# Routed-expert loop: separate score tiles, earlier row gathers, and re-based semaphore counts across Pool, ACT, DVE and PE

A Trainium2 kernel in raw Bass, reviewed for correctness before it was run.

## The reference

~~~python
import numpy as np
import jax
import jax.numpy as jnp
def _softmax(x, axis=-1):
    return jax.nn.softmax(x, axis=axis)
def _gelu(x):
    return jax.nn.gelu(x, approximate=True)
def _silu(x):
    return jax.nn.silu(x)
def _sigmoid(x):
    return jax.nn.sigmoid(x)
def _layernorm(x, axis=-1, eps=1e-05):
    m = jnp.mean(x, axis=axis, keepdims=True)
    v = jnp.var(x, axis=axis, keepdims=True)
    return (x - m) / jnp.sqrt(v + eps)
def _scatter_add(tgt, idx, src, axis=0):
    return tgt.at[idx].add(src)
def _segment_sum(src, seg, n):
    return jax.ops.segment_sum(src, seg, n)
kernel_name = 'mk_vit_tower_d1_tok_img768_r4_1c338b'
def setup_inputs(seed: int=0):
    np.random.seed(seed)
    _w = jnp.asarray
    def _rec_inputs():
        import jax
        import jax.numpy as jnp
        _rk = jax.random.key(seed)
        x = -0.00016672 + 0.999947 * jax.random.normal(jax.random.fold_in(_rk, 1), (32, 3, 96, 96), jnp.float32)
        return x
    x = _rec_inputs()
    def _L0_tok_setup():
        import jax, jax.numpy as jnp
        import numpy as np
        EPS = 1e-05
        PH = PW = 16
        def _layernorm(x, w, b):
            mu = jnp.mean(x, axis=-1, keepdims=True)
            var = jnp.mean(jnp.square(x - mu), axis=-1, keepdims=True)
            return (x - mu) * jax.lax.rsqrt(var + EPS) * w + b
        key = jax.random.key(seed)
        ks = jax.random.split(key, 4)
        B, C, H, Wimg = (64, 3, 96, 96)
        D = 192
        pd = PH * PW * C
        seq = H // PH * (Wimg // PW)
        return {'x': jax.random.normal(ks[0], (B, C, H, Wimg), dtype=jnp.float32), 'ln1_w': jnp.ones((pd,), jnp.float32), 'ln1_b': jnp.zeros((pd,), jnp.float32), 'W': jax.random.normal(ks[1], (pd, D), dtype=jnp.float32) * (1.0 / np.sqrt(pd)), 'b': jnp.zeros((D,), jnp.float32), 'ln2_w': jnp.ones((D,), jnp.float32), 'ln2_b': jnp.zeros((D,), jnp.float32), 'cls': jax.random.normal(ks[2], (1, D), dtype=jnp.float32), 'pos': jnp.zeros((seq + 1, D), jnp.float32)}
    _L0_tok_all = _L0_tok_setup()
    _L0_tok_in = {k: v for k, v in _L0_tok_all.items() if k in ('ln1_w', 'ln1_b', 'W', 'b', 'ln2_w', 'ln2_b', 'cls', 'pos')}
    del _L0_tok_all
    def _L0_attn_setup():
        import jax, jax.numpy as jnp
        import numpy as np
        BATCH, L, D, N = (8, 512, 192, 64)
        key = jax.random.key(seed)
        k_u, k_ar, k_ai, k_b, k_c, k_d = jax.random.split(key, 6)
        u = jax.random.normal(k_u, (BATCH, L, D), dtype=jnp.float32)
        A_re = -(0.5 + jax.random.uniform(k_ar, (D, N), dtype=jnp.float32))
        A_im = jax.random.normal(k_ai, (D, N), dtype=jnp.float32)
        B_mat = jax.random.normal(k_b, (D, N), dtype=jnp.float32)
        C_mat = jax.random.normal(k_c, (D, N), dtype=jnp.float32)
        delta = 0.001 + 0.1 * jax.random.uniform(k_d, (D,), dtype=jnp.float32)
        return {'u': u, 'A_re': A_re, 'A_im': A_im, 'B_mat': B_mat, 'C_mat': C_mat, 'delta': delta}
    _L0_attn_all = _L0_attn_setup()
    _L0_attn_in = {k: v for k, v in _L0_attn_all.items() if k in ('A_re', 'A_im', 'B_mat', 'C_mat', 'delta')}
    del _L0_attn_all
    def _L0_ffn_setup():
        import math
        import jax, jax.numpy as jnp
        import numpy as np
        B, L, D = (8, 1024, 192)
        E = 16
        TOP_K = 2
        F_EXP = 4 * D
        F_SH = F_EXP * 2 // 4
        key = jax.random.key(seed)
        ks = jax.random.split(key, 8)
        s = lambda fan_in: 1.0 / math.sqrt(fan_in)
        return {'hidden_states': jax.random.normal(ks[0], (B, L, D), jnp.float32), 'gate_weight': jax.random.uniform(ks[1], (E, D), jnp.float32, -s(D), s(D)), 'Wg': jax.random.uniform(ks[2], (E, F_EXP, D), jnp.float32, -s(D), s(D)), 'Wu': jax.random.uniform(ks[3], (E, F_EXP, D), jnp.float32, -s(D), s(D)), 'Wd': jax.random.uniform(ks[4], (E, D, F_EXP), jnp.float32, -s(F_EXP), s(F_EXP)), 'Ws_g': jax.random.uniform(ks[5], (F_SH, D), jnp.float32, -s(D), s(D)), 'Ws_u': jax.random.uniform(ks[6], (F_SH, D), jnp.float32, -s(D), s(D)), 'Ws_d': jax.random.uniform(ks[7], (D, F_SH), jnp.float32, -s(F_SH), s(F_SH))}
    _L0_ffn_all = _L0_ffn_setup()
    _L0_ffn_in = {k: v for k, v in _L0_ffn_all.items() if k in ('gate_weight', 'Wg', 'Wu', 'Wd', 'Ws_g', 'Ws_u', 'Ws_d')}
    del _L0_ffn_all
    return {'x': x, 'L0_tok_ln1_w': _L0_tok_in['ln1_w'], 'L0_tok_ln1_b': _L0_tok_in['ln1_b'], 'L0_tok_W': _L0_tok_in['W'], 'L0_tok_b': _L0_tok_in['b'], 'L0_tok_ln2_w': _L0_tok_in['ln2_w'], 'L0_tok_ln2_b': _L0_tok_in['ln2_b'], 'L0_tok_cls': _L0_tok_in['cls'], 'L0_tok_pos': _L0_tok_in['pos'], 'L0_attn_A_re': _L0_attn_in['A_re'], 'L0_attn_A_im': _L0_attn_in['A_im'], 'L0_attn_B_mat': _L0_attn_in['B_mat'], 'L0_attn_C_mat': _L0_attn_in['C_mat'], 'L0_attn_delta': _L0_attn_in['delta'], 'L0_ffn_gate_weight': _L0_ffn_in['gate_weight'], 'L0_ffn_Wg': _L0_ffn_in['Wg'], 'L0_ffn_Wu': _L0_ffn_in['Wu'], 'L0_ffn_Wd': _L0_ffn_in['Wd'], 'L0_ffn_Ws_g': _L0_ffn_in['Ws_g'], 'L0_ffn_Ws_u': _L0_ffn_in['Ws_u'], 'L0_ffn_Ws_d': _L0_ffn_in['Ws_d']}
def reference(x, L0_tok_ln1_w, L0_tok_ln1_b, L0_tok_W, L0_tok_b, L0_tok_ln2_w, L0_tok_ln2_b, L0_tok_cls, L0_tok_pos, L0_attn_A_re, L0_attn_A_im, L0_attn_B_mat, L0_attn_C_mat, L0_attn_delta, L0_ffn_gate_weight, L0_ffn_Wg, L0_ffn_Wu, L0_ffn_Wd, L0_ffn_Ws_g, L0_ffn_Ws_u, L0_ffn_Ws_d):
    import jax
    import jax.numpy as jnp
    def _L0_tok_ref(x, ln1_w, ln1_b, W, b, ln2_w, ln2_b, cls, pos):
        import jax, jax.numpy as jnp
        import numpy as np
        EPS = 1e-05
        PH = PW = 16
        def _layernorm(x, w, b):
            mu = jnp.mean(x, axis=-1, keepdims=True)
            var = jnp.mean(jnp.square(x - mu), axis=-1, keepdims=True)
            return (x - mu) * jax.lax.rsqrt(var + EPS) * w + b
        B, C, H, Wimg = x.shape
        nh, nw = (H // PH, Wimg // PW)
        p = x.reshape(B, C, nh, PH, nw, PW)
        p = jnp.transpose(p, (0, 2, 4, 3, 5, 1)).reshape(B, nh * nw, PH * PW * C)
        h = _layernorm(p, ln1_w, ln1_b)
        h = jnp.einsum('bsp,pd->bsd', h, W) + b
        h = _layernorm(h, ln2_w, ln2_b)
        cls_tok = jnp.broadcast_to(cls[None, :, :], (B, 1, cls.shape[-1]))
        out = jnp.concatenate([cls_tok, h], axis=1) + pos
        return out
    def _L0_attn_ref(u, A_re, A_im, B_mat, C_mat, delta):
        import jax, jax.numpy as jnp
        import numpy as np
        BATCH, L, D, N = (8, 512, 192, 64)
        A = (A_re + 1j * A_im).astype(jnp.complex64)
        dA = delta[:, None].astype(jnp.complex64) * A
        A_bar = jnp.exp(dA)
        B_bar = (A_bar - 1.0) / A * B_mat.astype(jnp.complex64)
        seq_len = u.shape[1]
        ell = jnp.arange(seq_len, dtype=jnp.float32)
        vand = jnp.exp(dA[:, :, None] * ell[None, None, :])
        coef = C_mat.astype(jnp.complex64) * B_bar
        K = jnp.einsum('dn,dnl->dl', coef, vand)
        nfft = 2 * seq_len
        Kf = jnp.fft.fft(K, n=nfft, axis=-1)
        u_dl = jnp.transpose(u, (0, 2, 1)).astype(jnp.complex64)
        uf = jnp.fft.fft(u_dl, n=nfft, axis=-1)
        y = jnp.fft.ifft(uf * Kf[None, :, :], axis=-1)[..., :seq_len].real
        return jnp.transpose(y, (0, 2, 1))
    def _L0_ffn_ref(hidden_states, gate_weight, Wg, Wu, Wd, Ws_g, Ws_u, Ws_d):
        import math
        import jax, jax.numpy as jnp
        import numpy as np
        B, L, D = (8, 1024, 192)
        E = 16
        TOP_K = 2
        F_EXP = 4 * D
        F_SH = F_EXP * 2 // 4
        b, l, d = hidden_states.shape
        n = b * l
        x = hidden_states.reshape(n, d)
        scores = jax.nn.sigmoid(x @ gate_weight.T)
        capacity = math.ceil(n / E * TOP_K)
        topk_score, topk_ids = jax.lax.top_k(scores.T, capacity)
        xg = x[topk_ids]
        gate = jax.nn.silu(jnp.einsum('ecd,efd->ecf', xg, Wg))
        up = jnp.einsum('ecd,efd->ecf', xg, Wu)
        out = jnp.einsum('ecf,edf->ecd', gate * up, Wd)
        out = out * topk_score[..., None]
        y = jnp.zeros((n, d), x.dtype).at[topk_ids.reshape(-1)].add(out.reshape(-1, d))
        y = y.reshape(b, l, d)
        shared = jax.nn.silu(hidden_states @ Ws_g.T) * (hidden_states @ Ws_u.T) @ Ws_d.T
        return y + shared
    h = _L0_tok_ref(x, L0_tok_ln1_w, L0_tok_ln1_b, L0_tok_W, L0_tok_b, L0_tok_ln2_w, L0_tok_ln2_b, L0_tok_cls, L0_tok_pos)
    h = h + _L0_attn_ref(_layernorm(h, axis=-1), L0_attn_A_re, L0_attn_A_im, L0_attn_B_mat, L0_attn_C_mat, L0_attn_delta)
    h = h + _L0_ffn_ref(_layernorm(h, axis=-1), L0_ffn_gate_weight, L0_ffn_Wg, L0_ffn_Wu, L0_ffn_Wd, L0_ffn_Ws_g, L0_ffn_Ws_u, L0_ffn_Ws_d)
    return h
_drawn_inputs = setup_inputs
def setup_inputs(seed=0):
    import zlib
    import numpy as np
    out = dict(_drawn_inputs(seed))
    spreads = {'L0_tok_ln1_w': (1.0, 0.2),
     'L0_tok_ln1_b': (0.0, 0.1),
     'L0_tok_b': (0.0, 0.1),
     'L0_tok_ln2_w': (1.0, 0.2),
     'L0_tok_ln2_b': (0.0, 0.1),
     'L0_tok_pos': (0.0, 0.1)}
    factors = {}
    for name, (base, spread) in spreads.items():
        noise = np.random.default_rng([zlib.crc32(name.encode()), seed]).standard_normal(out[name].shape)
        drawn = base * np.exp(spread * noise) if base else spread * noise
        out[name] = jnp.asarray(drawn.astype(out[name].dtype))
    for name, factor in factors.items():
        out[name] = (out[name] * factor).astype(out[name].dtype)
    return out
~~~

## The kernel before

This version passed the check below.

Parts that the change does not touch are left out, as marked.

~~~python
from contextlib import ExitStack
import math
import numpy as np
import concourse.bass as bass
from concourse import mybir
F32 = mybir.dt.float32
BF16 = mybir.dt.bfloat16
I32 = mybir.dt.int32
U32 = mybir.dt.uint32
ALU = mybir.AluOpType
ACT = mybir.ActivationFunctionType
P = 128
BATCH, SEQ, PATCH, D = 32, 36, 768, 192
L = SEQ + 1
TOK = BATCH * L
NPT = BATCH * SEQ
NT = NPT // P
CHUNKS = PATCH // P
HK = D // 2
DB = D - P
GT = 3
NG = NT // GT
NSTATE = 64
E, TOPK, F, FS = 16, 2, 4 * D, 4 * D * 2 // 4
CAP = math.ceil(TOK / E * TOPK)
REM = CAP - P
FC = F // P
FSC = FS // P
SEGS = P // E
SEG = TOK // SEGS
BSEG = BATCH // SEGS
ROW = D + E
ROUNDS = 15
PA, PB = 7, 6
EPS = 1e-5
MAGIC = float(1.5 * 2**23)
LN2_HI, LN2_LO = 0.693359375, -2.12194440e-4
PI2_HI, PI2_MID, PI2_LO = 6.28125, 0.0019350051879882812, 3.019916e-7
PIF = 3.1415925
def build(nc, x_rows, x_cols, w_in, ln1, ln1_out, pos, cls, ssm, delta, gate, w_gu, w_d, ws_gu, ws_d, out):
    table = nc.dram_tensor("token_table", (TOK, ROW), F32, kind="Internal").ap()
    out_rows = out.rearrange("b l d -> (b l) d")
    with ExitStack() as ctx:
        def sb(name, shape, dt=F32):
            return ctx.enter_context(nc.sbuf_tensor(name, shape, dt))
        def sem(name):
            return ctx.enter_context(nc.semaphore(name))
        bank = [ctx.enter_context(nc.psum_tensor(f"bank{i}", [P, 512], F32)) for i in range(8)]
# ... lines 49 to 127 left out
        within = sb("within", [P, 2, E])
        idx = sb("idx", [P, 2, E], U32)
        ws_gu_s = sb("ws_gu_s", [HK, 2, 2, FS])
        ws_d_s = sb("ws_d_s", [P, FSC, D])
        xr_free = xr[:].rearrange("p t c -> p (t c)")
        xc_free = xc[:].rearrange("p t c n -> p (t c n)")
        used = [0]
        def again(n, c):
            used[0] += n
            return xc_free[:, used[0] - n:used[0]].rearrange("p (c n) -> p c n", c=c)
        hs = again(FSC * GT * P, FSC)
        sg = again(2 * GT * P, 2)
        hc = sb("hc", [P, 2, FSC, BATCH])
        wgu_s = [xr_free[0:HK, 4 * F * s:4 * F * s + 4 * F].rearrange("p (k g f) -> p k g f", k=2, g=2) for s in range(2)]
        wd_s = [again(FC * D, FC) for s in range(2)]
        xs = [sb(f"xs{s}", [P, ROW]) for s in range(2)]
        xsr = [sb(f"xsr{s}", [REM, ROW]) for s in range(2)]
        xt = [sb(f"xt{s}", [HK, 2, CAP]) for s in range(2)]
        gidx = [sb(f"gidx{s}", [P, 2], U32) for s in range(2)]
        sidx = [sb(f"sidx{s}", [P, 2], U32) for s in range(2)]
        esg = again(2 * 3 * CAP, 2)
        hb = again(FC * CAP, FC)
        orow = [sb(f"orow{s}", [P, D]) for s in range(2)]
        orem = [sb(f"orem{s}", [REM, D]) for s in range(2)]
        ssm_in = sem("ssm_in"); w_in_in = sem("w_in_in"); ln_in = sem("ln_in"); pos_in = sem("pos_in")
        xc_in = [sem(f"xc_in{t}") for t in range(NT)]
        xr_in = [sem(f"xr_in{g}") for g in range(NG)]
        gate_in = sem("gate_in"); shared_in = sem("shared_in")
        wgu_in = [sem(f"wgu_in{s}") for s in range(2)]
        wd_in = [sem(f"wd_in{s}") for s in range(2)]
        consts_ready = sem("consts_ready"); pool_step = sem("pool_step"); dve_step = sem("dve_step")
        act_step = sem("act_step")
        trig_in = sem("trig_in"); trig_out = sem("trig_out"); abar_ready = sem("abar_ready")
# ... lines 161 to 167 left out
        x3_ready = sem("x3_ready"); x3t_ready = sem("x3t_ready"); xt_copied = sem("xt_copied")
        gate_ready = sem("gate_ready"); score_ps = sem("score_ps"); score_ready = sem("score_ready")
        rowscore_ps = sem("rowscore_ps"); rowscore_ready = sem("rowscore_ready"); table_written = sem("table_written")
        counts_ready = sem("counts_ready"); totals_ready = sem("totals_ready")
        ties_counted = sem("ties_counted"); ties_summed = sem("ties_summed")
        chosen_counted = sem("chosen_counted"); chosen_summed = sem("chosen_summed")
        onehot_ready = sem("onehot_ready"); slots_ready = sem("slots_ready")
        slots_counted = sem("slots_counted"); idx_ready = sem("idx_ready")
        sh_gu = sem("sh_gu"); sh_silu = sem("sh_silu"); sh_free = sem("sh_free"); sh_hidden = sem("sh_hidden")
        sh_down = sem("sh_down"); sh_added = sem("sh_added"); base_written = sem("base_written")
        gathered = [sem(f"gathered{s}") for s in range(2)]
        scattered = [sem(f"scattered{s}") for s in range(2)]
        index_copied = sem("index_copied"); turned = sem("turned"); xt_ready = sem("xt_ready")
        gu_done = sem("gu_done"); silu_done = sem("silu_done"); hidden_ready = sem("hidden_ready")
        down_done = sem("down_done"); orow_ready = sem("orow_ready"); orem_ready = sem("orem_ready")
        NPARAM_DMAS = 2
        block = ctx.enter_context(nc.Block())
        def patch_rows(a, q):
            return a.rearrange("(b l) f -> b l f", l=L)[:, 1 + NT * q:1 + NT * q + NT, :].rearrange("b t f -> b (t f)")
        QUARTERS = SEQ // NT
        def cls_rows(a):
            return a.rearrange("(b l) f -> b l f", l=L)[:, 0, :]
        @block.sync
        def _(sp):
            sp.dma_start(ssm_s[:], ssm).then_inc(ssm_in, 16)
            sp.dma_start(delta_s[:], delta).then_inc(ssm_in, 16)
            sp.dma_start(w_in_s[:], w_in).then_inc(w_in_in, 16)
            sp.dma_start(ln1_s[:], ln1).then_inc(w_in_in, 16)
            for t in range(NT):
                sp.dma_start(xc[:, t], x_cols[t]).then_inc(xc_in[t], 16)
                if t == 0:
                    sp.dma_start(rowv[:], ln1_out[None, :, :].to_broadcast([P, 3, D])).then_inc(ln_in, 16)
                if t % GT == GT - 1:
                    g = t // GT
# ... lines 202 to 211 left out
            for q in range(QUARTERS):
                sp.dma_start(patch_rows(table, q), rows[q::QUARTERS, 0:NT, :].rearrange("p t f -> p (t f)")).then_inc(table_written, 16)
            sp.dma_start(cls_rows(table), rows[0:BATCH, NT, :]).then_inc(table_written, 16)
            sp.wait_ge(sh_added, NT + 1)
            for q in range(QUARTERS):
                sp.dma_start(patch_rows(out_rows, q), base[q::QUARTERS, 0:NT, :].rearrange("p t f -> p (t f)")).then_inc(base_written, 16)
            sp.dma_start(cls_rows(out_rows), base[0:BATCH, NT, :]).then_inc(base_written, 16)
            with sp.Fori(0, E // 2 - 1) as i:
                for s in range(2):
                    sp.wait_ge(gu_done, 4 * i + 2 * s + 2)
                    sp.dma_start(wgu_s[s][:], w_gu[bass.ds(2 * i + (2 + s), 1)].rearrange("o p k g f -> p (o k) g f")).then_inc(wgu_in[s], 16)
                    sp.wait_ge(down_done, 2 * i + s + 1)
                    sp.dma_start(wd_s[s][:], w_d[bass.ds(2 * i + (2 + s), 1)].rearrange("o p c d -> p (o c) d")).then_inc(wd_in[s], 16)
        @block.gpsimd
        def _(pool):
            g = nc.gpsimd
            steps = [0]
            def link(ins):
                steps[0] += 1
                ins.then_inc(pool_step, 1)
                pool.wait_ge(pool_step, steps[0])
            for q in range(QUARTERS):
                pool.dma_start(posb[q::QUARTERS].rearrange("p t d -> p (t d)"), pos[1 + NT * q:1 + NT * q + NT, :].rearrange("(o t) d -> o (t d)", o=1).to_broadcast([BATCH, NT * D])
                               ).then_inc(pos_in, 16)
            pool.dma_start(h[0:BATCH, NT, :], cls.to_broadcast([BATCH, D])).then_inc(pos_in, 16)
            pool.dma_start(u[0:BATCH, NT, :], pos[0:1, :].to_broadcast([BATCH, D])).then_inc(pos_in, 16)
            g.memset(ident[:], 0.0).then_inc(pool_step, 1)
            g.memset(ident_pair[:], 0.0).then_inc(pool_step, 1)
            g.memset(same_expert_f[:], 0.0).then_inc(pool_step, 1)
            g.memset(gate_w[:, :, 0:P - E], 0.0).then_inc(pool_step, 1)
            g.memset(gate_w[:, :, P:], 0.0).then_inc(pool_step, 1)
            g.memset(y_b[:], 0.0).then_inc(pool_step, 1)
            g.memset(zeros[:], 0.0).then_inc(pool_step, 1)
            g.memset(ones[:], 1.0).then_inc(pool_step, 1)
            g.memset(eps[:], EPS).then_inc(pool_step, 1)
            g.memset(mv4[:], 1.0).then_inc(pool_step, 1)
            g.memset(mv3[:], 1.0).then_inc(pool_step, 1)
            steps[0] = 11
            pool.wait_ge(pool_step, steps[0])
            link(g.affine_select(out=ident[:], in_=ident[:], compare_op=ALU.not_equal, fill=1.0, base=0,
                                 pattern=[[-1, P]], channel_multiplier=1))
# ... lines 253 to 273 left out
            def complex_mul(out2, a2, b2, m):
                (orr, oi), (ar, ai), (br, bi) = out2, a2, b2
                t = [c[:, :, 0:m, :] for c in ct]
                g.tensor_tensor(t[0], ar, br, ALU.mult).then_inc(pool_step, 1)
                g.tensor_tensor(t[1], ai, bi, ALU.mult).then_inc(pool_step, 1)
                g.tensor_tensor(t[2], ar, bi, ALU.mult).then_inc(pool_step, 1)
                g.tensor_tensor(t[3], ai, br, ALU.mult).then_inc(pool_step, 1)
                steps[0] += 4
                pool.wait_ge(pool_step, steps[0])
                g.tensor_tensor(orr, t[0], t[1], ALU.subtract).then_inc(pool_step, 1)
                g.tensor_tensor(oi, t[2], t[3], ALU.add).then_inc(pool_step, 1)
                steps[0] += 2
                pool.wait_ge(pool_step, steps[0])
            def q(a, m):
                return qq[:, :, a:a + m, 0, :], qq[:, :, a:a + m, 1, :]
# ... lines 289 to 295 left out
            link(g.memset(qq[:, :, 0, 1, :], 0.0))
            pool.wait_ge(abar_ready, 4)
            complex_mul(q(2, 1), q(1, 1), q(1, 1), 1)
            complex_mul(q(3, 2), q(1, 2), rep(q(2, 1), 2), 2)
# ... lines 300 to 303 left out
            complex_mul(one(q24), one(q12), one(q12), 1)
            complex_mul(p_(4, 3), p_(0, 3), rep(one(q24), 3), 3)
            g.tensor_scalar(pp[:, :, :, 1, :], pp[:, :, :, 1, :], -1.0, None, ALU.mult).then_inc(powers_ready, 1)
            pool.wait_ge(ln_in, 16)
            pool.wait_ge(pos_in, 16 * (2 + QUARTERS))
            g.tensor_tensor(h[0:BATCH, NT, :], h[0:BATCH, NT, :], u[0:BATCH, NT, :], ALU.add).then_inc(posb_ready, 1)
            link(g.tensor_tensor(posb[:], posb[:], rowv[:, 2:3, :].to_broadcast([P, NT, D]), ALU.add))
            for k in range(NG):
                ts = slice(GT * k, GT * k + GT)
                pool.wait_ge(hn_ready, GT * (k + 1))
                link(g.tensor_tensor(hp[:, ts], hp[:, ts], rowv[:, 1:2, :].to_broadcast([P, GT, D]), ALU.mult))
                g.tensor_tensor(h[:, ts], hp[:, ts], posb[:, ts], ALU.add).then_inc(h_ready, 1)
            def gather(s, e, n):
                if n > 0:
                    pool.wait_ge(turned, 2 * n - 1 + s)
                link(g.tensor_copy(gidx[s][:, 0:1], idx[:, 0, e]))
                link(g.tensor_copy(gidx[s][0:REM, 1:2], idx[0:REM, 1, e]))
                g.indirect_dma_start(xs[s][:, :], None, table, bass.IndirectOffsetOnAxis(ap=gidx[s][:, 0:1], axis=0)).then_inc(gathered[s], 16)
                g.indirect_dma_start(xsr[s][:, :], None, table, bass.IndirectOffsetOnAxis(ap=gidx[s][0:REM, 1:2], axis=0)).then_inc(gathered[s], 16)
            pool.wait_ge(idx_ready, 2)
            pool.wait_ge(table_written, 16 * (QUARTERS + 1))
            for s in range(2):
                gather(s, slice(s, s + 1), 0)
            pool.wait_ge(base_written, 16 * (QUARTERS + 1))
            before_loop = steps[0]
            PER = 8
            def body(i, last):
                for s in range(2):
                    n0 = 4 if not last else 2
                    at = before_loop + (PER * i + 4 * s if not last else PER * (E // 2 - 1) + 2 * s)
                    pool.wait_ge(orow_ready, 2 * i + s + 1)
                    pool.wait_ge(orem_ready, 2 * i + s + 1)
                    e = bass.ds(2 * i + s, 1)
                    if s == 0:
                        pool.wait_ge(scattered[1], 32 * i)
                    else:
                        pool.wait_ge(scattered[0], 32 * i + 32)
                    g.tensor_copy(sidx[s][:, 0:1], idx[:, 0, e]).then_inc(pool_step, 1)
                    g.tensor_copy(sidx[s][0:REM, 1:2], idx[0:REM, 1, e]).then_inc(pool_step, 1)
                    pool.wait_ge(pool_step, at + 2)
                    pool.sem_inc(index_copied, 1)
                    g.indirect_dma_start(out_rows, bass.IndirectOffsetOnAxis(ap=sidx[s][:, 0:1], axis=0), orow[s][:, :], None,
                                         compute_op=ALU.add).then_inc(scattered[s], 16)
                    g.indirect_dma_start(out_rows, bass.IndirectOffsetOnAxis(ap=sidx[s][0:REM, 1:2], axis=0), orem[s][:, :], None,
                                         compute_op=ALU.add).then_inc(scattered[s], 16)
                    if not last:
                        e2 = bass.ds(2 * i + (s + 2), 1)
                        g.tensor_copy(gidx[s][:, 0:1], idx[:, 0, e2]).then_inc(pool_step, 1)
                        g.tensor_copy(gidx[s][0:REM, 1:2], idx[0:REM, 1, e2]).then_inc(pool_step, 1)
                        pool.wait_ge(pool_step, at + 4)
                        pool.sem_inc(index_copied, 1)
                        g.indirect_dma_start(xs[s][:, :], None, table, bass.IndirectOffsetOnAxis(ap=gidx[s][:, 0:1], axis=0)).then_inc(gathered[s], 16)
                        g.indirect_dma_start(xsr[s][:, :], None, table, bass.IndirectOffsetOnAxis(ap=gidx[s][0:REM, 1:2], axis=0)).then_inc(gathered[s], 16)
            with pool.Fori(0, E // 2 - 1) as i:
                body(i, False)
            body(E // 2 - 1, True)
            pool.wait_ge(scattered[0], 32 * (E // 2))
            pool.wait_ge(scattered[1], 32 * (E // 2))
        @block.scalar
        def _(act):
            a = nc.scalar
            act.wait_ge(w_in_in, 32)
            for c in range(CHUNKS):
                a.activation(wl[:, c, :], w_in_s[:, c, :], ACT.Copy, scale=ln1_s[:, 0, c:c + 1]).then_inc(wl_ready, 1)
            act.wait_ge(trig_in, 1)
            a.activation(cw[6][:], cw[4][:], ACT.Sin).then_inc(trig_out, 1)
            a.activation(cw[7][:], cw[5][:], ACT.Sin).then_inc(trig_out, 1)
            act.wait_ge(consts_ready, 1)
            def sqrt_of(k, mv, ts, n):
                act.wait_ge(var_ready, n)
                a.activation(sd[:, k, ts], mv[:, ts, 1], ACT.Sqrt, bias=eps[:, 0:1]).then_inc(sd_ready, 1)
            def turn_out(k):
                act.wait_ge(ut_ready, k + 1)
                ts = slice(GT * k, GT * k + GT)
                pa = bank[5][:, 0:GT * P].rearrange("p (t n) -> p n t", t=GT)
                pb = bank[6][0:DB, 0:GT * P].rearrange("p (t n) -> p n t", t=GT)
# ... lines 380 to 385 left out
            for k in range(NG + 1):
                if k < NG:
                    ts = slice(GT * k, GT * k + GT)
                    n += 1
                    sqrt_of(1, mv2, ts, n)
                    act.wait_ge(norm_ready, n)
                    for t in range(GT * k, GT * k + GT):
                        a.activation(hp[:, t], hp[:, t], ACT.Identity, bias=shift[:, 1, t:t + 1],
                                     scale=rstd[:, 1, t:t + 1]).then_inc(hn_ready, 1)
                if k >= 1:
                    j = k - 1
                    ts = slice(GT * j, GT * j + GT + (j == NG - 1))
                    n += 1
                    sqrt_of(2, mv3, ts, n)
                    act.wait_ge(norm_ready, n)
                    for t in range(GT * j, GT * j + GT):
                        a.activation(u[:, t], h[:, t], ACT.Identity, bias=shift[:, 2, t:t + 1],
                                     scale=rstd[:, 2, t:t + 1]).then_inc(u_ready, 1)
                    if j == NG - 1:
                        a.activation(u[0:BATCH, NT], h[0:BATCH, NT], ACT.Identity, bias=shift[0:BATCH, 2, NT:],
                                     scale=rstd[0:BATCH, 2, NT:]).then_inc(u_ready, 1)
                    turn_out(j)
            act.wait_ge(ut_ready, NG + 1)
            a.copy(ucls[:, 0:1], bank[7][:, 0:1]).then_inc(ua_ready, 1)
            a.copy(ucls[0:DB, 1:2], bank[7][0:DB, BATCH:BATCH + 1]).then_inc(ua_ready, 1)
            a.copy(ucls[DB:P, 1:2], bank[7][0:DB, BATCH:BATCH + 1]).then_inc(ua_ready, 1)
            act.wait_ge(conv_b_done, 1)
            a.copy(y_b[0:DB, 0:NPT // 2], acc_b[0:DB, :]).then_inc(yb_ready, 1)
            a.copy(y_b[DB:P, NPT // 2:NPT], acc_b[DB:P, :]).then_inc(yb_ready, 1)
            for k in range(NG):
                ts = slice(GT * k, GT * k + GT + (k == NG - 1))
                n += 1
                sqrt_of(3, mv4, ts, n)
                act.wait_ge(norm_ready, n)
                for t in range(ts.start, ts.stop):
                    m = P if t < NT else BATCH
                    a.activation(rows[0:m, t, 0:D], base[0:m, t], ACT.Identity, bias=shift[0:m, 3, t:t + 1],
                                 scale=rstd[0:m, 3, t:t + 1]).then_inc(x3_ready, 1)
                for t in range(ts.start, ts.stop):
                    m = P if t < NT else BATCH
                    act.wait_ge(x3t_ready, t + 1)
                    a.copy(x_t[:, :, P * t:P * t + m],
                           bank[5 + t % 2][0:HK, 0:2 * P].rearrange("p (k n) -> p k n", k=2)[:, :, 0:m]).then_inc(xt_copied, 1)
            act.wait_ge(score_ps, 1)
            a.activation(score[:], bank[4][:, 0:SEG], ACT.Sigmoid).then_inc(score_ready, 1)
            act.wait_ge(rowscore_ps, 1)
            rs = bank[7][:, 0:E * (NT + 1)].rearrange("p (t e) -> p t e", e=E)
            a.activation(rows[:, 0:NT, D:], rs[:, 0:NT, :], ACT.Sigmoid).then_inc(rowscore_ready, 1)
            a.activation(rows[0:BATCH, NT, D:], rs[0:BATCH, NT, :], ACT.Sigmoid).then_inc(rowscore_ready, 1)
            with act.Fori(0, NG) as i:
                for f in range(FSC):
                    act.wait_ge(sh_gu, FSC * i + f + 1)
                    if f < 2:
                        act.wait_ge(sh_free, FSC * i + f + 1)
                    a.activation(sg[:, f % 2, :], bank[2 * (f % 2)][:, 0:GT * P], ACT.Silu).then_inc(sh_silu, 1)
            act.wait_ge(sh_gu, FSC * NG + 1)
            a.activation(hc[:, 0], bank[4][:, 0:FSC * BATCH].rearrange("p (f n) -> p f n", f=FSC), ACT.Silu).then_inc(sh_silu, 1)
            def body(i, s):
                for hh in range(2):
                    act.wait_ge(gu_done, 4 * i + 2 * s + hh + 1)
                    a.activation(esg[:, hh], bank[hh][:, 0:3 * CAP], ACT.Silu).then_inc(silu_done, 1)
                act.wait_ge(down_done, 2 * i + s + 1)
                act.wait_ge(scattered[s], 32 * i)
                a.activation(orow[s][:], bank[4][:, 0:D], ACT.Copy, scale=xs[s][:, bass.ds(2 * i + (D + s), 1)]).then_inc(orow_ready, 1)
            with act.Fori(0, E // 2) as i:
                for s in range(2):
                    body(i, s)
        @block.vector
        def _(dve):
            v = nc.vector
            steps = [0]
            def link(ins):
                steps[0] += 1
                ins.then_inc(dve_step, 1)
                dve.wait_ge(dve_step, steps[0])
            def tt(o, x, y, op):
                link(v.tensor_tensor(o, x, y, op))
            def ts_(o, x, s1, s2, op0, op1=None):
                if op1 is None:
                    link(v.tensor_scalar(o, x, s1, None, op0))
                else:
                    link(v.tensor_scalar(o, x, s1, s2, op0, op1))
            def stt(o, x, s, y, op0, op1):
                link(v.scalar_tensor_tensor(out=o, in0=x, scalar=s, in1=y, op0=op0, op1=op1))
            dve.sem_inc(sh_free, 2)
            dve.wait_ge(ssm_in, 16 * NPARAM_DMAS)
            re, im, bm, cm = (ssm_s[:, k] for k in range(4))
            dl = delta_s[:, :, None].to_broadcast([P, 2, NSTATE])
            xr_, yi, n_, r_, y1, y2, sn, co, ep, tmp = (c[:] for c in cw)
            tt(xr_, re, dl, ALU.mult)
            tt(yi, im, dl, ALU.mult)
            ts_(n_, yi, 1.0 / (2 * math.pi), MAGIC, ALU.mult, ALU.add)
            ts_(n_, n_, MAGIC, None, ALU.subtract)
            stt(y1, n_, -PI2_HI, yi, ALU.mult, ALU.add)
            stt(y1, n_, -PI2_MID, y1, ALU.mult, ALU.add)
            stt(y1, n_, -PI2_LO, y1, ALU.mult, ALU.add)
            ts_(y1, y1, PIF, -PIF, ALU.min, ALU.max)
            ts_(y2, y1, -1.0, None, ALU.mult)
            tt(y2, y1, y2, ALU.max)
            v.tensor_scalar(y2, y2, -1.0, math.pi / 2, ALU.mult, ALU.add).then_inc(trig_in, 1)
            ts_(n_, xr_, 1.0 / math.log(2), MAGIC, ALU.mult, ALU.add)
            ts_(n_, n_, MAGIC, None, ALU.subtract)
            ts_(n_, n_, -126.0, 127.0, ALU.max, ALU.min)
            stt(r_, n_, -LN2_HI, xr_, ALU.mult, ALU.add)
# ... lines 490 to 515 left out
            for k in range(NG):
                dve.wait_ge(xr_in[k], 16)
                for t in range(GT * k, GT * k + GT):
                    v.bn_stats(st[:, t, 0], xr[:, t, 0:PATCH // 2]).then_inc(dve_step, 1)
                    v.bn_stats(st[:, t, 1], xr[:, t, PATCH // 2:]).then_inc(dve_step, 1)
                    steps[0] += 2
                dve.wait_ge(dve_step, steps[0])
                for t in range(GT * k, GT * k + GT):
                    link(v.bn_aggr(mv1[:, t], st[:, t].rearrange("p a b -> p (a b)")))
# ... lines 525 to 537 left out
            def stats(src, mv, ts):
                for t in range(ts.start, ts.stop):
                    m = P if t < NT else BATCH
                    v.bn_stats(st[0:m, t, 0], src[0:m, t, 0:D]).then_inc(dve_step, 1)
                    steps[0] += 1
                dve.wait_ge(dve_step, steps[0])
                for t in range(ts.start, ts.stop):
                    m = P if t < NT else BATCH
# ... lines 546 to 568 left out
            for l in range(L):
                for k in range(2):
                    if l:
                        dve.wait_ge(dve_step, steps[0] - 1)
                    v.tensor_tensor_reduce(ttr_out[:, k], pp[:, k, l // PB].rearrange("p a b -> p (a b)"),
                                           qq[:, k, l % PB].rearrange("p a b -> p (a b)"), 1.0, 0.0, ALU.mult, ALU.add,
                                           kern[:, k, l:l + 1]).then_inc(dve_step, 1)
                    steps[0] += 1
            dve.wait_ge(dve_step, steps[0])
            dve.wait_ge(ua_ready, 3 * NG + 3)
            for k in range(2):
# ... lines 580 to 584 left out
            for l in range(SEQ):
                for c, (src, acc, k) in enumerate(chains):
# ... lines 587 to 593 left out
                    else:
                        dve.wait_ge(dve_step, steps[0] - 1)
                        ins = v.scalar_tensor_tensor(out=a3[:, :, l:], in0=s3[:, :, 0:SEQ - l], scalar=kern[:, k, l:l + 1],
                                                     in1=a3[:, :, l:], op0=ALU.mult, op1=ALU.add)
                    steps[0] += 1
                    ins.then_inc(dve_step, 1)
                    if l == SEQ - 1 and c == 0:
                        dve.wait_ge(dve_step, steps[0])
                        v.sem_inc(conv_b_done, 1)
            dve.wait_ge(dve_step, steps[0])
            v.sem_inc(conv_a_done, 1)
            for k in range(NG):
# ... lines 606 to 621 left out
            PER = ROUNDS // NG * 4 + 0
            def count(i, r, at):
                link_at(v.tensor_tensor(cand[:], kth[:].to_broadcast([P, 3]), trial[:, bass.ds(ROUNDS // NG * i + r, 1), :].rearrange("p o c -> p (o c)"), ALU.bitwise_or), at + 1)
                for j in range(3):
# ... lines 626 to 628 left out
            def link_at(ins, value):
                ins.then_inc(dve_step, 1)
                dve.wait_ge(dve_step, value)
            def update(i, r, at):
                dve.wait_ge(totals_ready, ROUNDS // NG * i + r + 1)
                link_at(v.tensor_scalar(passed[:], bank[7][:, 0:3], CAP - 0.5, 0.0, ALU.is_ge, ALU.add, accum_out=npass[:]), at + 2)
# ... lines 635 to 681 left out
            for e in range(E):
                v.tensor_scalar(ohe[:, e], oh[:], same_expert_f[:, e:e + 1], None, ALU.mult).then_inc(onehot_ready, 1)
            dve.wait_ge(sh_silu, FSC * NG + 1)
            v.tensor_tensor(hc[:, 1], hc[:, 0], bank[4][:, FSC * BATCH:2 * FSC * BATCH].rearrange("p (f n) -> p f n", f=FSC),
                            ALU.mult).then_inc(sh_hidden, 1)
            for e in range(E):
# ... lines 688 to 690 left out
                v.tensor_scalar(le[:, 0], bank[e % 4][:, 0:SEG], slot_col[:, 0:1], 0.0, ALU.is_le, ALU.add,
                                accum_out=within[:, 0, e:e + 1]).then_inc(slots_counted, 1)
                v.tensor_scalar(le[0:REM, 1], bank[e % 4][0:REM, 256:256 + SEG], slot_col[0:REM, 1:2], 0.0, ALU.is_le, ALU.add,
                                accum_out=within[0:REM, 1, e:e + 1]).then_inc(slots_counted, 1)
            dve.wait_ge(slots_counted, 2 * E)
            v.scalar_tensor_tensor(out=idx[:, 0], in0=bank[6][:, 0:E], scalar=float(SEG), in1=within[:, 0],
                                   op0=ALU.mult, op1=ALU.add).then_inc(idx_ready, 1)
            v.scalar_tensor_tensor(out=idx[0:REM, 1], in0=bank[6][0:REM, E:2 * E], scalar=float(SEG), in1=within[0:REM, 1],
                                   op0=ALU.mult, op1=ALU.add).then_inc(idx_ready, 1)
            dve.wait_ge(sh_down, NT + 1)
            v.tensor_tensor(base[0:BATCH, NT], base[0:BATCH, NT], bank[5][0:BATCH, 0:D], ALU.add).then_inc(sh_added, 1)
            def turn_out(s, n):
                dve.wait_ge(turned, n)
                v.tensor_copy(xt[s][:], bank[6 + s][0:HK, 0:2 * CAP].rearrange("p (k n) -> p k n", k=2)).then_inc(xt_ready, 1)
            loop_steps = steps[0]
            def body(i, s, last):
                for hh in range(2):
                    dve.wait_ge(silu_done, 4 * i + 2 * s + hh + 1)
                    v.tensor_tensor(hb[:, 3 * hh:3 * hh + 3].rearrange("p f n -> p (f n)"), esg[:, hh],
                                    bank[2 + hh][:, 0:3 * CAP], ALU.mult).then_inc(hidden_ready, 1)
                    if hh == 0 and not (last and s == 1):
                        turn_out(1 - s, 2 * i + s + 2)
                dve.wait_ge(down_done, 2 * i + s + 1)
                dve.wait_ge(scattered[s], 32 * i)
                at = loop_steps + 6 * i + 3 * s
                sc = xsr[s][:, bass.ds(2 * i + (D + s), 1)]
                for j in range(4):
                    ps = bank[5][32 * j:32 * j + REM, 0:D]
                    if j == 0:
                        ins = v.tensor_scalar(orem[s][:], ps, sc, None, ALU.mult)
                    else:
                        ins = v.scalar_tensor_tensor(out=orem[s][:], in0=ps, scalar=sc, in1=orem[s][:], op0=ALU.mult, op1=ALU.add)
                    if j < 3:
                        ins.then_inc(dve_step, 1)
                        dve.wait_ge(dve_step, at + j + 1)
                    else:
                        ins.then_inc(orem_ready, 1)
            turn_out(0, 1)
            with dve.Fori(0, E // 2 - 1) as i:
                for s in range(2):
                    body(i, s, False)
            for s in range(2):
                body(E // 2 - 1, s, True)
        @block.tensor
        def _(pe):
            mm = nc.tensor.matmul
            pe.wait_ge(consts_ready, 1)
            pe.wait_ge(wl_ready, CHUNKS)
            for c in range(CHUNKS):
                mm(bank[4][:, 0:D], ones[:], wl[:, c], start=(c == 0), stop=(c == CHUNKS - 1))
# ... lines 741 to 769 left out
            def back(t):
# ... lines 771 to 775 left out
                nc.tensor.transpose(bank[t % 4][0:m, 0:P], ya, ident[:])
                mm(bank[t % 4][0:m, P:D], yb, ident_pair[:], start=True, stop=True).then_inc(y_rows, 1)
            def forth(t):
                m = P if t < NT else BATCH
# ... lines 780 to 810 left out
            def totals(n):
                pe.wait_ge(counts_ready, 3 * n)
                mm(bank[7][:, 0:3], same_expert[:], cnt[:], start=True, stop=True).then_inc(totals_ready, 1)
            with pe.Fori(0, NG) as i:
                n = 0
# ... lines 816 to 842 left out
            mm(bank[7][:, 4:6], same_expert[:], cgt[:], start=True, stop=True)
            mm(bank[7][:, 6:7], before[:], cgt[:, 1:2], start=True, stop=True).then_inc(ties_summed, 1)
            pe.wait_ge(chosen_counted, 1)
            mm(bank[7][:, 8:9], before[:], totb[:], start=True, stop=True).then_inc(chosen_summed, 1)
            for e in range(E):
                pe.wait_ge(onehot_ready, e + 1)
# ... lines 849 to 852 left out
                mm(bank[e % 4][:, 0:SEG], ohe[:, e, 0:P], rh[:, 0:SEG], start=True, stop=True)
                mm(bank[e % 4][0:REM, 256:256 + SEG], ohe[:, e, P:CAP], rh[:, 0:SEG], start=True, stop=True).then_inc(slots_ready, 1)
            pe.wait_ge(sh_hidden, 1)
            pe.wait_ge(sh_added, NT)
            for f in range(FSC):
                last = mm(bank[5][0:BATCH, 0:D], hc[:, 1, f], ws_d_s[:, f], start=(f == 0), stop=(f == FSC - 1))
            last.then_inc(sh_down, 1)
            def turn(s, n):
                pe.wait_ge(gathered[s], 32 * n)
                for k in range(2):
                    ks = slice(HK * k, HK * k + HK)
                    nc.tensor.transpose(bank[6 + s][0:HK, CAP * k:CAP * k + P], xs[s][:, ks], ident[:])
                    last = nc.tensor.transpose(bank[6 + s][0:HK, CAP * k + P:CAP * k + CAP], xsr[s][:, ks], ident[0:REM, 0:REM])
                last.then_inc(turned, 1)
            def body(i, s, last_pair):
                pe.wait_ge(xt_ready, 2 * i + s + 1)
                pe.wait_ge(wgu_in[s], 16 * i + 16)
                for hh in range(2):
                    pe.wait_ge(hidden_ready, 4 * i + 2 * s + hh)
                    for j in range(3):
                        f = 3 * hh + j
                        for g in range(2):
                            for k in range(2):
                                last = mm(bank[2 * g + hh][:, CAP * j:CAP * j + CAP], wgu_s[s][:, k, g, P * f:P * f + P], xt[s][:, k],
                                          start=(k == 0), stop=(k == 1))
                    last.then_inc(gu_done, 1)
                    if hh == 0 and not (last_pair and s == 1):
                        turn(1 - s, i + 1 + s)
                pe.wait_ge(wd_in[s], 16 * i + 16)
                pe.wait_ge(hidden_ready, 4 * i + 2 * s + 1)
                pe.wait_ge(orow_ready, 2 * i + s)
                pe.wait_ge(orem_ready, 2 * i + s)
                for f in range(FC):
                    if f == 3:
                        pe.wait_ge(hidden_ready, 4 * i + 2 * s + 2)
                    mm(bank[4][:, 0:D], hb[:, f, 0:P], wd_s[s][:, f], start=(f == 0), stop=(f == FC - 1))
                for f in range(FC):
                    j = f % 4
                    last = mm(bank[5][32 * j:32 * j + REM, 0:D], hb[:, f, P:CAP], wd_s[s][:, f], start=(f < 4), stop=(f >= 2))
                last.then_inc(down_done, 1)
            turn(0, 1)
            with pe.Fori(0, E // 2 - 1) as i:
                for s in range(2):
                    body(i, s, False)
            for s in range(2):
                body(E // 2 - 1, s, True)
def kernel(**inputs):
    import concourse.bacc as bacc
    from concourse.bass_utils import run_bass_kernel_spmd
    a = {k: np.ascontiguousarray(v) for k, v in inputs.items()}
    def halves(m):
        return np.moveaxis(m.reshape(*m.shape[:-2], 2, HK, m.shape[-1]), -3, -2)
    def channels(m):
        return np.stack([m[:P], np.concatenate([m[P:], m[P:]])], axis=1)
# ... lines 907 to 928 left out
    for name, m in data.items():
        m = np.ascontiguousarray(m)
        arrays[f"in_{name}"] = m
        args.append(nc.dram_tensor(f"in_{name}", m.shape, mybir.dt.from_np(m.dtype), kind="ExternalInput").ap())
    out = nc.dram_tensor("out_0", (BATCH, L, D), F32, kind="ExternalOutput").ap()
# ... lines 934 to 937 left out
~~~

## The change

The change takes the routing scores out of the gathered rows into small tiles `xscore` and `xrscore`, so that `xs` and `xsr` are free once the transposed rows are copied out, and the gather for expert e+2 can start before expert e has finished. Pool is reorganised into one `expert` routine that first gathers ahead and then adds the finished rows to the output, one expert after another. A new semaphore `rows_added` tells ACT and DVE when an output-row buffer may be refilled. Initial increments are added on `orow_ready`, `orem_ready`, `hidden_ready` and `rows_added`, and the re-based `hidden_ready` waits let PE start the second half of an expert's gate/up products earlier.

~~~diff
--- before.py
+++ after.py
@@ -141,8 +141,10 @@
         wgu_s = [xr_free[0:HK, 4 * F * s:4 * F * s + 4 * F].rearrange("p (k g f) -> p k g f", k=2, g=2) for s in range(2)]
         wd_s = [again(FC * D, FC) for s in range(2)]
         xs = [sb(f"xs{s}", [P, ROW]) for s in range(2)]
         xsr = [sb(f"xsr{s}", [REM, ROW]) for s in range(2)]
+        xscore = [sb(f"xscore{s}", [P, E]) for s in range(2)]
+        xrscore = [sb(f"xrscore{s}", [REM, E]) for s in range(2)]
         xt = [sb(f"xt{s}", [HK, 2, CAP]) for s in range(2)]
         gidx = [sb(f"gidx{s}", [P, 2], U32) for s in range(2)]
         sidx = [sb(f"sidx{s}", [P, 2], U32) for s in range(2)]
         esg = again(2 * 3 * CAP, 2)
@@ -176,10 +178,10 @@
         sh_gu = sem("sh_gu"); sh_silu = sem("sh_silu"); sh_free = sem("sh_free"); sh_hidden = sem("sh_hidden")
         sh_down = sem("sh_down"); sh_added = sem("sh_added"); base_written = sem("base_written")
         gathered = [sem(f"gathered{s}") for s in range(2)]
         scattered = [sem(f"scattered{s}") for s in range(2)]
-        index_copied = sem("index_copied"); turned = sem("turned"); xt_ready = sem("xt_ready")
-        gu_done = sem("gu_done"); silu_done = sem("silu_done"); hidden_ready = sem("hidden_ready")
+        index_copied = sem("index_copied"); rows_added = sem("rows_added"); turned = sem("turned"); xt_ready = sem("xt_ready")
+        scores_copied = sem("scores_copied"); gu_done = sem("gu_done"); silu_done = sem("silu_done"); hidden_ready = sem("hidden_ready")
         down_done = sem("down_done"); orow_ready = sem("orow_ready"); orem_ready = sem("orem_ready")
         NPARAM_DMAS = 2
         block = ctx.enter_context(nc.Block())
         def patch_rows(a, q):
@@ -312,57 +314,58 @@
                 ts = slice(GT * k, GT * k + GT)
                 pool.wait_ge(hn_ready, GT * (k + 1))
                 link(g.tensor_tensor(hp[:, ts], hp[:, ts], rowv[:, 1:2, :].to_broadcast([P, GT, D]), ALU.mult))
                 g.tensor_tensor(h[:, ts], hp[:, ts], posb[:, ts], ALU.add).then_inc(h_ready, 1)
-            def gather(s, e, n):
-                if n > 0:
-                    pool.wait_ge(turned, 2 * n - 1 + s)
-                link(g.tensor_copy(gidx[s][:, 0:1], idx[:, 0, e]))
-                link(g.tensor_copy(gidx[s][0:REM, 1:2], idx[0:REM, 1, e]))
+            before_loop = steps[0] + 4
+            PER = 4
+            def column(e):
+                return slice(e, e + 1) if isinstance(e, int) else bass.ds(e, 1)
+            def gather(e, s, at):
+                g.tensor_copy(gidx[s][:, 0:1], idx[:, 0, column(e)]).then_inc(pool_step, 1)
+                g.tensor_copy(gidx[s][0:REM, 1:2], idx[0:REM, 1, column(e)]).then_inc(pool_step, 1)
+                pool.wait_ge(pool_step, at)
+                pool.sem_inc(index_copied, 1)
                 g.indirect_dma_start(xs[s][:, :], None, table, bass.IndirectOffsetOnAxis(ap=gidx[s][:, 0:1], axis=0)).then_inc(gathered[s], 16)
                 g.indirect_dma_start(xsr[s][:, :], None, table, bass.IndirectOffsetOnAxis(ap=gidx[s][0:REM, 1:2], axis=0)).then_inc(gathered[s], 16)
+            def add_rows(e, s, at):
+                g.tensor_copy(sidx[s][:, 0:1], idx[:, 0, column(e)]).then_inc(pool_step, 1)
+                g.tensor_copy(sidx[s][0:REM, 1:2], idx[0:REM, 1, column(e)]).then_inc(pool_step, 1)
+                pool.wait_ge(pool_step, at)
+                pool.wait_ge(orow_ready, e + 2)
+                pool.wait_ge(orem_ready, e + 2)
+                pool.sem_inc(index_copied, 1)
+                g.indirect_dma_start(out_rows, bass.IndirectOffsetOnAxis(ap=sidx[s][:, 0:1], axis=0), orow[s][:, :], None,
+                                     compute_op=ALU.add).then_inc(scattered[s], 16)
+                g.indirect_dma_start(out_rows, bass.IndirectOffsetOnAxis(ap=sidx[s][0:REM, 1:2], axis=0), orem[s][:, :], None,
+                                     compute_op=ALU.add).then_inc(scattered[s], 16)
+            def expert(e, s, rounds):
+                if not isinstance(e, int) or e + 2 < E:
+                    pool.wait_ge(xt_ready, e + 1)
+                    gather(e + 2, s, before_loop + PER * e + 2)
+                    at = before_loop + PER * e + 4
+                else:
+                    at = before_loop + PER * (E - 2) + 2 * (e - (E - 2)) + 2
+                if rounds is not None:
+                    pool.wait_ge(scattered[1 - s], 32 * rounds)
+                    pool.sem_inc(rows_added, 1)
+                add_rows(e, s, at)
             pool.wait_ge(idx_ready, 2)
             pool.wait_ge(table_written, 16 * (QUARTERS + 1))
             for s in range(2):
-                gather(s, slice(s, s + 1), 0)
+                gather(s, s, steps[0] + 2 * s + 2)
             pool.wait_ge(base_written, 16 * (QUARTERS + 1))
-            before_loop = steps[0]
-            PER = 8
-            def body(i, last):
-                for s in range(2):
-                    n0 = 4 if not last else 2
-                    at = before_loop + (PER * i + 4 * s if not last else PER * (E // 2 - 1) + 2 * s)
-                    pool.wait_ge(orow_ready, 2 * i + s + 1)
-                    pool.wait_ge(orem_ready, 2 * i + s + 1)
-                    e = bass.ds(2 * i + s, 1)
-                    if s == 0:
-                        pool.wait_ge(scattered[1], 32 * i)
-                    else:
-                        pool.wait_ge(scattered[0], 32 * i + 32)
-                    g.tensor_copy(sidx[s][:, 0:1], idx[:, 0, e]).then_inc(pool_step, 1)
-                    g.tensor_copy(sidx[s][0:REM, 1:2], idx[0:REM, 1, e]).then_inc(pool_step, 1)
-                    pool.wait_ge(pool_step, at + 2)
-                    pool.sem_inc(index_copied, 1)
-                    g.indirect_dma_start(out_rows, bass.IndirectOffsetOnAxis(ap=sidx[s][:, 0:1], axis=0), orow[s][:, :], None,
-                                         compute_op=ALU.add).then_inc(scattered[s], 16)
-                    g.indirect_dma_start(out_rows, bass.IndirectOffsetOnAxis(ap=sidx[s][0:REM, 1:2], axis=0), orem[s][:, :], None,
-                                         compute_op=ALU.add).then_inc(scattered[s], 16)
-                    if not last:
-                        e2 = bass.ds(2 * i + (s + 2), 1)
-                        g.tensor_copy(gidx[s][:, 0:1], idx[:, 0, e2]).then_inc(pool_step, 1)
-                        g.tensor_copy(gidx[s][0:REM, 1:2], idx[0:REM, 1, e2]).then_inc(pool_step, 1)
-                        pool.wait_ge(pool_step, at + 4)
-                        pool.sem_inc(index_copied, 1)
-                        g.indirect_dma_start(xs[s][:, :], None, table, bass.IndirectOffsetOnAxis(ap=gidx[s][:, 0:1], axis=0)).then_inc(gathered[s], 16)
-                        g.indirect_dma_start(xsr[s][:, :], None, table, bass.IndirectOffsetOnAxis(ap=gidx[s][0:REM, 1:2], axis=0)).then_inc(gathered[s], 16)
-            with pool.Fori(0, E // 2 - 1) as i:
-                body(i, False)
-            body(E // 2 - 1, True)
+            expert(0, 0, None)
+            with pool.Fori(0, E // 2 - 2) as i:
+                expert(2 * i + 1, 1, i + 1)
+                expert(2 * i + 2, 0, i + 1)
+            for e in range(E - 3, E):
+                expert(e, e % 2, (e + 1) // 2)
             pool.wait_ge(scattered[0], 32 * (E // 2))
             pool.wait_ge(scattered[1], 32 * (E // 2))
         @block.scalar
         def _(act):
             a = nc.scalar
+            act.sem_inc(orow_ready, 1)
             act.wait_ge(w_in_in, 32)
             for c in range(CHUNKS):
                 a.activation(wl[:, c, :], w_in_s[:, c, :], ACT.Copy, scale=ln1_s[:, 0, c:c + 1]).then_inc(wl_ready, 1)
             act.wait_ge(trig_in, 1)
@@ -444,10 +447,10 @@
                 for hh in range(2):
                     act.wait_ge(gu_done, 4 * i + 2 * s + hh + 1)
                     a.activation(esg[:, hh], bank[hh][:, 0:3 * CAP], ACT.Silu).then_inc(silu_done, 1)
                 act.wait_ge(down_done, 2 * i + s + 1)
-                act.wait_ge(scattered[s], 32 * i)
-                a.activation(orow[s][:], bank[4][:, 0:D], ACT.Copy, scale=xs[s][:, bass.ds(2 * i + (D + s), 1)]).then_inc(orow_ready, 1)
+                act.wait_ge(rows_added, 2 * i + s + 1)
+                a.activation(orow[s][:], bank[4][:, 0:D], ACT.Copy, scale=xscore[s][:, bass.ds(2 * i + s, 1)]).then_inc(orow_ready, 1)
             with act.Fori(0, E // 2) as i:
                 for s in range(2):
                     body(i, s)
         @block.vector
@@ -467,8 +470,11 @@
                     link(v.tensor_scalar(o, x, s1, s2, op0, op1))
             def stt(o, x, s, y, op0, op1):
                 link(v.scalar_tensor_tensor(out=o, in0=x, scalar=s, in1=y, op0=op0, op1=op1))
             dve.sem_inc(sh_free, 2)
+            dve.sem_inc(hidden_ready, 2)
+            dve.sem_inc(orem_ready, 1)
+            dve.sem_inc(rows_added, 2)
             dve.wait_ge(ssm_in, 16 * NPARAM_DMAS)
             re, im, bm, cm = (ssm_s[:, k] for k in range(4))
             dl = delta_s[:, :, None].to_broadcast([P, 2, NSTATE])
             xr_, yi, n_, r_, y1, y2, sn, co, ep, tmp = (c[:] for c in cw)
@@ -699,22 +705,28 @@
                                    op0=ALU.mult, op1=ALU.add).then_inc(idx_ready, 1)
             dve.wait_ge(sh_down, NT + 1)
             v.tensor_tensor(base[0:BATCH, NT], base[0:BATCH, NT], bank[5][0:BATCH, 0:D], ALU.add).then_inc(sh_added, 1)
             def turn_out(s, n):
-                dve.wait_ge(turned, n)
+                dve.wait_ge(turned, n + 1)
+                if not isinstance(n, int) or n > 0:
+                    dve.wait_ge(orow_ready, n)
+                v.tensor_copy(xscore[s][:], xs[s][:, D:]).then_inc(scores_copied, 1)
+                v.tensor_copy(xrscore[s][:], xsr[s][:, D:]).then_inc(scores_copied, 1)
                 v.tensor_copy(xt[s][:], bank[6 + s][0:HK, 0:2 * CAP].rearrange("p (k n) -> p k n", k=2)).then_inc(xt_ready, 1)
             loop_steps = steps[0]
+            def column(e):
+                return slice(e, e + 1) if isinstance(e, int) else bass.ds(e, 1)
             def body(i, s, last):
                 for hh in range(2):
                     dve.wait_ge(silu_done, 4 * i + 2 * s + hh + 1)
                     v.tensor_tensor(hb[:, 3 * hh:3 * hh + 3].rearrange("p f n -> p (f n)"), esg[:, hh],
                                     bank[2 + hh][:, 0:3 * CAP], ALU.mult).then_inc(hidden_ready, 1)
                     if hh == 0 and not (last and s == 1):
-                        turn_out(1 - s, 2 * i + s + 2)
+                        turn_out(1 - s, 2 * i + s + 1)
                 dve.wait_ge(down_done, 2 * i + s + 1)
-                dve.wait_ge(scattered[s], 32 * i)
+                dve.wait_ge(rows_added, 2 * i + s + 1)
                 at = loop_steps + 6 * i + 3 * s
-                sc = xsr[s][:, bass.ds(2 * i + (D + s), 1)]
+                sc = xrscore[s][:, column(2 * i + s)]
                 for j in range(4):
                     ps = bank[5][32 * j:32 * j + REM, 0:D]
                     if j == 0:
                         ins = v.tensor_scalar(orem[s][:], ps, sc, None, ALU.mult)
@@ -724,9 +736,9 @@
                         ins.then_inc(dve_step, 1)
                         dve.wait_ge(dve_step, at + j + 1)
                     else:
                         ins.then_inc(orem_ready, 1)
-            turn_out(0, 1)
+            turn_out(0, 0)
             with dve.Fori(0, E // 2 - 1) as i:
                 for s in range(2):
                     body(i, s, False)
             for s in range(2):
@@ -867,9 +879,9 @@
             def body(i, s, last_pair):
                 pe.wait_ge(xt_ready, 2 * i + s + 1)
                 pe.wait_ge(wgu_in[s], 16 * i + 16)
                 for hh in range(2):
-                    pe.wait_ge(hidden_ready, 4 * i + 2 * s + hh)
+                    pe.wait_ge(hidden_ready, 4 * i + 2 * s + hh + 1)
                     for j in range(3):
                         f = 3 * hh + j
                         for g in range(2):
                             for k in range(2):
@@ -878,14 +890,14 @@
                     last.then_inc(gu_done, 1)
                     if hh == 0 and not (last_pair and s == 1):
                         turn(1 - s, i + 1 + s)
                 pe.wait_ge(wd_in[s], 16 * i + 16)
-                pe.wait_ge(hidden_ready, 4 * i + 2 * s + 1)
-                pe.wait_ge(orow_ready, 2 * i + s)
-                pe.wait_ge(orem_ready, 2 * i + s)
+                pe.wait_ge(hidden_ready, 4 * i + 2 * s + 3)
+                pe.wait_ge(orow_ready, 2 * i + s + 1)
+                pe.wait_ge(orem_ready, 2 * i + s + 1)
                 for f in range(FC):
                     if f == 3:
-                        pe.wait_ge(hidden_ready, 4 * i + 2 * s + 2)
+                        pe.wait_ge(hidden_ready, 4 * i + 2 * s + 4)
                     mm(bank[4][:, 0:D], hb[:, f, 0:P], wd_s[s][:, f], start=(f == 0), stop=(f == FC - 1))
                 for f in range(FC):
                     j = f % 4
                     last = mm(bank[5][32 * j:32 * j + REM, 0:D], hb[:, f, P:CAP], wd_s[s][:, f], start=(f < 4), stop=(f >= 2))
~~~

## The check

The check is the build for the chip, then a run in the instruction-level simulator with its race detector on. The run must end, and the outputs must be finite and agree with the reference within bounds. The ways it can end:

A. it passes
B. a data race: two accesses to the same memory (SBUF, PSUM or DRAM) that nothing orders, a PSUM bank conflict among them
C. a semaphore race: a wait that different increments can meet, or an increment or clear that is not ordered with a wait and can change what the wait sees
D. deadlock or hang: instructions wait on each other for ever, whether the build finds the cycle, the simulator stops, or the run times out
E. NaN or inf turns up in an output or on the way
F. wrong values: finite, but they differ from the reference by more than the check allows
G. a read of memory that was never written or still holds another tile's data, or an access out of bounds
H. the build refuses the kernel: no space, an operand or instruction that the hardware rules do not allow, or a check of the builder such as low-precision accumulation
I. the chip stops the program with an error

## The review, before the run

Constants: CAP = 148, REM = 20, E = 16. Expert n = 2i+s.

**`pool_step`.** The two opening gathers wait for steps+2 and steps+4, and `before_loop` is steps+4. Experts 0 to 13 each add four, waited at +4e+2 and +4e+4. Expert 14 waits at +58 and expert 15 at +60, and 56+2+2 = 60. The loop covers experts 1 to 12 and the tail 13 to 15.

**`hidden_ready` (starts at 2).** Before refilling banks hh and 2+hh, PE waits for `4 * i + 2 * s + hh + 1`, which is 2n+hh−1 real increments. That is the product of expert n−1, half hh. This also protects `esg[hh]`. The down products wait for +3 and +4, which are real 2n+1 and 2n+2. For n = 0 both halves pass at once, but `xt_ready >= 1` already follows DVE's slot-count reads of banks 0–3.

**`orow_ready`, `orem_ready` (start at 1).** PE waits for n+1, so banks 4 and 5 of expert n−1 have been read. Pool waits for e+2, so expert e is ready.

**`rows_added` (starts at 2).** After Pool's increment in expert e the value is 2+e, and the scatter of e−1 has landed. ACT and DVE wait for n+1, so scatter n−2 has landed and `orow[s]` and `orem[s]` are free. Two engines increment it. Pool's first increment follows `xt_ready >= 2`, which follows DVE's `sem_inc`, so the increments are ordered.

**`scattered`.** Expert 2i+1 waits for `scattered[0]` at 32(i+1) and expert 2i+2 for `scattered[1]` at 32(i+1). The tail uses 224, 224 and 256. Accumulating scatters stay serial, and `sidx[s]` is rewritten only after scatter e−2.

**`xs`, `xsr`, `gidx`.** Gather e+2 waits for `xt_ready >= e+1`. That follows `turned`, hence the earlier gather's completion, and the score copies that DVE issues before the `xt` copy.

**Score tiles.** This is the place that deserves the least trust, because nobody waits on `scores_copied`.
- ACT reads `xscore[s]` after `down_done`. PE's `xt_ready` wait precedes that, and its increment sits on the `xt` copy, two DVE instructions after the `xscore` copy.
- The order therefore rests on DVE finishing in program order. The Trainium skill's PSUM page calls this queue strict FIFO and attaches increments to completion. The accepted `dve.wait_ge(dve_step, steps[0] - 1)` chains already need DVE increments in order.
- DVE's own read of `xrscore` passes through the same `down_done` chain, so it is not a bare read-after-write.
- Refilling `xscore[s]` for expert n waits for `orow_ready >= n`, which is ACT's read for n−2.
- Refilling `xrscore[s]` has no semaphore edge from the last `orem` instruction of n−2. It is a same-engine write after read, with a product and a copy between. Only a checker that rejects bare program order for this would object.

**Deadlock.** PE's turn of n+1 needs Pool past `add_rows(n-2)`. That needs the rows of n−2, whose `rows_added` increment comes before `add_rows(n-3)`. DVE's `turn_out(n+1)` needs `orow` of n−1, which needs `down_done` for n−1 and `rows_added >= n`. Each edge points to earlier work. Experts 14 and 15 gather nothing, and Pool never waits beyond `xt_ready` 14.

**PSUM.** PE fills banks 1 and 3 while ACT reads bank 0 and DVE bank 2. The turn for n+1 writes the bank of n−1, already copied out.

**Shapes and values.** `xs[s][:, D:]` is 16 wide and fully gathered. Column 2i+s reaches 15. `column` handles both integers and loop expressions, and nested products of expressions already occur in `32 * n`. The arithmetic is unchanged.

**Space.** The tiles add 256 bytes per partition. Total use is not visible, and the reuse of `xc` hints at pressure.

Chances: A 75%, B 13%, C 3%, D 2%, E 1%, F 1%, G 1%, H 4%, I 0%.

Forecast: A

## The result

The version failed with a data race.

~~~text
RaceCondition: Single-core race (core 0)
WRITE(xrscore0) without proper synchronization with prior op READ(xrscore0) which is DVE instruction #620, but this WRITE is only synchronized with DVE instructions through #619.
Prior Instruction I-1808 : DVE TensorScalarPtr wait:S[dve_step]>=R[DVE_tmp_1805] out=[dt.float32@orem0_set:[[192, 20], [1, 192]]] in=[dt.float32@bank5_set+49152:[[512, 20], [1, 192]], dt.float32@xrscore0_set:R[DVE_tmp_1793][[16, 20], [1, 1]], dt.float32@orem0_set:[[192, 20], [1, 192]]] op0=AluOpType.mult reverse0=False op1=AluOpType.add reverse1=False apply_transpose=False is_tensor_scalar_addr=False is_scalar_tensor_tensor=True is_tensor_tensor_scan=False negate_second_output=False  update:S[orem_ready]++1
Current Instruction I-1818 : DVE TensorCopy out=[dt.float32@xrscore0_set:[[16, 20], [1, 16]]] in=[dt.float32@xsr0_set+192:[[208, 20], [1, 16]]]  update:S[scores_copied]++1
~~~

## The repair

A later version passed the same check. Against the failing version:

~~~diff
--- before.py
+++ after.py
@@ -703,18 +703,19 @@
                                    op0=ALU.mult, op1=ALU.add).then_inc(idx_ready, 1)
             v.scalar_tensor_tensor(out=idx[0:REM, 1], in0=bank[6][0:REM, E:2 * E], scalar=float(SEG), in1=within[0:REM, 1],
                                    op0=ALU.mult, op1=ALU.add).then_inc(idx_ready, 1)
             dve.wait_ge(sh_down, NT + 1)
             v.tensor_tensor(base[0:BATCH, NT], base[0:BATCH, NT], bank[5][0:BATCH, 0:D], ALU.add).then_inc(sh_added, 1)
             def turn_out(s, n):
                 dve.wait_ge(turned, n + 1)
                 if not isinstance(n, int) or n > 0:
                     dve.wait_ge(orow_ready, n)
+                    dve.wait_ge(orem_ready, n)
                 v.tensor_copy(xscore[s][:], xs[s][:, D:]).then_inc(scores_copied, 1)
                 v.tensor_copy(xrscore[s][:], xsr[s][:, D:]).then_inc(scores_copied, 1)
                 v.tensor_copy(xt[s][:], bank[6 + s][0:HK, 0:2 * CAP].rearrange("p (k n) -> p k n", k=2)).then_inc(xt_ready, 1)
             loop_steps = steps[0]
             def column(e):
                 return slice(e, e + 1) if isinstance(e, int) else bass.ds(e, 1)
             def body(i, s, last):
                 for hh in range(2):
                     dve.wait_ge(silu_done, 4 * i + 2 * s + hh + 1)
~~~

## Why

The fault is one missing wait in front of a tile refill. The change gives DVE two parts on `xrscore[s]`. DVE reads it through `sc = xrscore[s][:, column(2 * i + s)]` in the four `orem` instructions of expert n. DVE later refills it with `v.tensor_copy(xrscore[s][:], xsr[s][:, D:])` inside `turn_out(s, n)`.

Take the refill for n = 2. It stands in `body(0, 1)`, after the product for hh = 0. Before it come these waits:

- `dve.wait_ge(turned, n + 1)` waits for 3.
- `dve.wait_ge(orow_ready, n)` waits for 2. One of those is the initial increment, so this is ACT's row for expert 0.

The last reader of `xrscore[0]` is the j = 3 instruction of expert 0 in `body(0, 0)`. It takes the `else` branch `ins.then_inc(orem_ready, 1)`, not `dve_step`. The j = 0 to 2 instructions increment `dve_step`, and each is waited for by the next.

The message fits this. I-1808 is a `TensorScalarPtr` on `orem0` and `xrscore0`; it waits on `dve_step` and ends with `S[orem_ready]++1`. DVE is known to have finished through #619, which is read here as the j = 2 instruction that I-1808 waited for. I-1818, the `TensorCopy` into `xrscore0`, has no proof that #620 is done. The register-held column places the read in the loop, not the tail; the trip is not counted out.

No indirect path supplies the edge either. For the refill of expert n:

- PE's last `orem_ready` wait behind `orow_ready` and `silu_done` is the one for expert n−2, at n−1. That covers `orem` only through expert n−3.
- Pool's gather for n precedes `add_rows(n-2)`. The last `orem` it has waited for is also that of n−3.
- `rows_added` at n−1, which ACT needed for expert n−2, precedes `add_rows(n-3)`.

The old kernel read the score from `xsr[s]`. Pool refilled that buffer only after `pool.wait_ge(orem_ready, 2 * i + s + 1)`. Pool's gather, `gathered`, PE's turn and `turned` carried that order on to DVE. With the score in its own tile the gather for expert n was moved ahead of the wait for the rows of n−2, and that edge was lost.

The repair adds one line, `dve.wait_ge(orem_ready, n)`. With the initial increment of 1, the value n means that the `orem` rows of experts 0 to n−2 are complete. Expert n−2 is the last reader of the tile being refilled. DVE itself made those increments earlier in its order, so the wait cannot deadlock. It orders the refill behind the read for both values of s, in the loop and in the tail, so it cures the missing order and does not merely hide the report. The later version passed.

The earlier gather on Pool took the old edge away, but the repair leaves it in place and puts the order on DVE instead. `before_loop`, the `rows_added` counts, the `hidden_ready` offsets and the PE waits are untouched by the repair and have no part in this fault. The unwaited `scores_copied` is not the fault either, since the repaired version still never waits on it.

## On a chip

Nothing shown settles whether a chip would give wrong rows. The Trainium skill's VectorE page ("VectorE: DVE Perf Modes") measures stale data for a same-engine read after a write and says that one intervening DVE instruction removes it. This is a write after a read with the `hb` product and the `xscore` copy in between, so harm looks unlikely, but that is an inference and not a measurement.

## The review in hindsight

The review named the cause and chose another letter. It wrote that refilling `xrscore[s]` "has no semaphore edge from the last `orem` instruction of n−2", and then let it pass with "Only a checker that rejects bare program order for this would object."

The step took it as likely that program order on one engine satisfies the race detector. For this tile it leaned on "a same-engine write after read, with a product and a copy between". The strict FIFO and the `dve.wait_ge(dve_step, steps[0] - 1)` chains, which it cited for the unwaited `scores_copied`, show something else. A wait on an increment attached to a DVE compute instruction covers the DVE compute instructions before it, but here that wait was missing.

The code gave warnings before any run. `link` waits after every DVE instruction passed to it, and the four `orem` instructions wait on `dve_step` between themselves. The twin tile `xscore` got its release wait `dve.wait_ge(orow_ready, n)`, while `xrscore`, refilled on the next line, got none. The old kernel also held the matching `orem_ready` wait on Pool before `xsr` was refilled.

The claim that the unwaited `scores_copied` is harmless held, since the repaired version leaves it so. The counting of `pool_step`, `rows_added` and `hidden_ready` is consistent with the repaired version's pass.

## What to carry to other kernels

When data moves from a shared buffer into a tile of its own, list the last reader of the new tile and find the wait that releases each refill; the old buffer's release wait need not cover the new tile. If two tiles are refilled side by side but read by different engines, check the release of each separately. In this run the race detector refused a write after a read on DVE that had no semaphore edge covering the read itself. Here the `dve_step` chain covered the instructions before the last one, which increments a different semaphore.
